# A change to a kernel

A Trainium2 kernel in Tile for eight cores. Each change is traced through the code before it is run; then its result is given, and at the end why.

## The inputs

From the reference program:

~~~python
kernel_name = 'mk_prb_d1_jaxref_r8_249ffe'
~~~

The reference program's inputs, by name, type and shape, before any split over the cores:

~~~text
L0_attn_u: bfloat16 [2, 2048, 128]
L0_attn_in_proj_w: bfloat16 [642, 128]
L0_attn_conv_w: bfloat16 [384, 1, 4]
L0_attn_conv_b: bfloat16 [384]
L0_attn_dt_bias: bfloat16 [2]
L0_attn_A_log: bfloat16 [2]
L0_attn_D_param: bfloat16 [2]
L0_attn_norm_w: bfloat16 [256]
L0_attn_out_proj_w: bfloat16 [128, 256]
L0_ffn_gate_w: bfloat16 [8, 128]
L0_ffn_w1: bfloat16 [8, 341, 128]
L0_ffn_w2: bfloat16 [8, 341, 128]
L0_ffn_w3: bfloat16 [8, 128, 341]
~~~

## The kernel

This version passes the check below. Lines that stand in the diff are not repeated here, as marked.

~~~python
import numpy as np
import concourse.bass as bass
from concourse import mybir
BF = mybir.dt.bfloat16
F32 = mybir.dt.float32
ACT = mybir.ActivationFunctionType
# ... lines 7 to 13 stand in the diff
        "L0_ffn_w2": (ALL, None, None),
        "L0_ffn_w3": (ALL, None, None),
    }
def core_table():
    t = np.zeros((8, 128, 8), np.float32)
    for r in range(8):
        j = r % 4
        t[r, :, 0] = 1.0 if j > 0 else 0.0
        t[r, :, 1] = 1.0 if j > 0 else 0.0
        t[r, :, 2] = 1.0 if j > 1 else 0.0
        t[r, :, 3] = 1.0 if j > 2 else 0.0
        t[r, :, 4] = 1.0 - t[r, :, 2]
        t[r, :, 5] = 1.0 - t[r, :, 3]
    return t
def kernel(tc, ins, outs):
    nc = tc.nc
    pe, dve, act, pool, sp = nc.tensor, nc.vector, nc.scalar, nc.gpsimd, nc.sync
    u = ins["L0_attn_u"].rearrange("b l d -> (b l) d")
    ins = {k: (v[tuple(slice(None) for _ in v.shape)]) for k, v in ins.items()}
# ... lines 33 to 77 stand in the diff
        wo = sb.tile([128, 256], BF, name="wo")
# ... lines 79 to 90 stand in the diff
        pool.affine_select(out=identf[:], in_=onesf[:], pattern=[[1, 128]], compare_op=ALU.is_equal, fill=0.0, base=0, channel_multiplier=-1)
        upf = sb.tile([128, 128], F32, name="upf")
# ... lines 93 to 100 stand in the diff
            t = sb.tile([128, 4], F32, name="rst")
            dve.tensor_scalar(out=x[:], in0=src, scalar1=eps, scalar2=None, op0=ALU.add)
            dve.tensor_scalar(out=g[:], in0=x[:].bitcast(mybir.dt.int32), scalar1=1, scalar2=None, op0=ALU.logical_shift_right)
            dve.tensor_scalar(out=y[:].bitcast(mybir.dt.int32), in0=g[:], scalar1=-1.0, scalar2=float(0x5F3759DF), op0=ALU.mult, op1=ALU.add)
            for _ in range(3):
# ... lines 106 to 155 stand in the diff
        act.activation(out=rstd[:], in_=mv[:, :, 1], func=ACT.Sqrt, bias=epst[:])
        dve.reciprocal(out=rstd[:], in_=rstd[:])
        dve.tensor_tensor(out=rstd[:, 4:5], in0=rstd[:, 4:5], in1=tab[:, 0:1], op=ALU.mult)
# ... lines 159 to 196 stand in the diff
            ag = rot.tile([128, 4, 128], F32, name="ag", tag="ag", bufs=2)
            dve.tensor_tensor(out=ag[:], in0=prv, in1=cum[:, h, :].unsqueeze(2).broadcast_to([128, 4, 128]), op=ALU.subtract)
# ... lines 199 to 244 stand in the diff
        R = sb.tile([128, 3, 128], F32, name="R")
        pay = sb.tile([128, 130], BF, name="pay")
        dve.tensor_copy(R[:, 0, :], psS[:, 0:128])
        for i in range(1, 4):
            dst = R[:, i, :] if i < 3 else pay[:, 0:128]
            dve.scalar_tensor_tensor(out=dst, in0=R[:, i - 1, :], scalar=Ec[:, i, 127:128], in1=psS[:, i * 128:(i + 1) * 128], op0=ALU.mult, op1=ALU.add)
        pp = sb.tile([128, 3], F32, name="pp")
        dve.tensor_copy(pp[:, 0:1], Ec[:, 0, 127:128])
        for i in range(1, 3):
            dve.tensor_tensor(out=pp[:, i:i + 1], in0=pp[:, i - 1:i], in1=Ec[:, i, 127:128], op=ALU.mult)
        dve.tensor_tensor(out=pay[:, 128:130].bitcast(F32), in0=pp[:, 2:3], in1=Ec[:, 3, 127:128], op=ALU.mult)
        sall = sb.tile([128, 8, 130], BF, name="sall")
# ... lines 257 to 321 stand in the diff
        cf = sb.tile([128, 4], F32, name="cf")
        dve.tensor_scalar(out=cf[:, 3:4], in0=selD[:, 1, :], scalar1=tab[:, 2:3], scalar2=tab[:, 4:5], op0=ALU.mult, op1=ALU.add)
        dve.tensor_scalar(out=cf[:, 2:3], in0=selD[:, 2, :], scalar1=tab[:, 3:4], scalar2=tab[:, 5:6], op0=ALU.mult, op1=ALU.add)
        dve.tensor_scalar(out=cf[:, 1:2], in0=cf[:, 2:3], scalar1=tab[:, 2:3], scalar2=None, op0=ALU.mult)
        dve.tensor_scalar(out=cf[:, 0:1], in0=cf[:, 2:3], scalar1=cf[:, 3:4], scalar2=tab[:, 1:2], op0=ALU.mult, op1=ALU.mult)
        sin = sb.tile([128, 128], F32, name="sin")
        dve.tensor_scalar(out=sin[:], in0=sel[:, 0, 0:128], scalar1=cf[:, 0:1], scalar2=None, op0=ALU.mult)
        dve.scalar_tensor_tensor(out=sin[:], in0=sel[:, 1, 0:128], scalar=cf[:, 1:2], in1=sin[:], op0=ALU.mult, op1=ALU.add)
        dve.scalar_tensor_tensor(out=sin[:], in0=sel[:, 2, 0:128], scalar=tab[:, 3:4], in1=sin[:], op0=ALU.mult, op1=ALU.add)
        stot = sb.tile([128, 4, 128], BF, name="stot")
        dve.tensor_copy(stot[:, 0, :], sin[:])
        for i in range(1, 4):
            dve.scalar_tensor_tensor(out=stot[:, i, :], in0=sin[:], scalar=pp[:, i - 1:i], in1=R[:, i - 1, :], op0=ALU.mult, op1=ALU.add)
# ... lines 335 to 395 stand in the diff
~~~

## The check

Each version is built for the chip and then run in the instruction-level simulator with its race detector on. The run must end, and the outputs must be finite and agree with the reference within bounds. A version can fail by a data race, a semaphore race, a deadlock, NaN or inf, wrong values, a read of memory that it has not written, or a refusal by the build. The simulator fills memory that was never written with NaN and refuses most reads of bytes that still belong to an earlier tile. Tile gives a tile its slot at its first write; tiles of one tag take their slots in the order in which the code first writes them, while other ready work may be reordered; a deadlock over slots is found when the kernel is built.

## Change 1, to the kernel above

~~~diff
--- before.py
+++ after.py
@@ -7,7 +7,7 @@
 ALU = mybir.AluOpType
 ALL = ("core_a", "core_b", "hbm")
 GROUPS = [list(range(8))]
-M3 = (128, 128, 85)
+M3 = (113, 113, 115)
 def input_shard_spec():
     return {
         "L0_ffn_w1": (ALL, None, None),
@@ -33,45 +33,49 @@
     win = ins["L0_attn_in_proj_w"]
     pid = nc.partition_id()
     table = nc.inline_tensor(core_table(), name="core_table")
+    AP = bass.AP
     with (
         tc.sbuf_pool(name="sb", bufs=1) as sb,
         tc.sbuf_pool(name="rot", bufs=3) as rot,
         tc.psum_pool(name="ps", bufs=1) as ps,
+        tc.manual_schedule(engines={mybir.EngineType.Activation}),
     ):
-        def mt(name):
-            return ps.tile([128, 512], F32, name=name, tag="m", bufs=3)
-        def mtb(name):
-            return ps.tile([128, 1024], BF, name=name, tag="m", bufs=3)
-        wn = sb.tile([128, 5, 128], BF, name="wn")
-        act.dma_start(out=wn[:], in_=win[0:640, :].rearrange("(j p) c -> p j c", p=128))
+        def bank(name, tag="m"):
+            return ps.tile([128, 512], F32, name=name, tag=tag, bufs={"m": 3, "h1": 2, "h2": 2, "acc": 1}[tag])
+        def bankb(name, tag="m"):
+            return ps.tile([128, 1024], BF, name=name, tag=tag, bufs={"m": 3, "h1": 2, "h2": 2, "acc": 1}[tag])
+        def bcast_row(ap1d, n):
+            return ap1d.unsqueeze(0).broadcast_to([128, n])
+        alog = sb.tile([128, 2], BF, name="alog")
+        act.dma_start(out=alog[:], in_=bcast_row(ins["L0_attn_A_log"], 2))
+        wx = sb.tile([128, 3, 128], BF, name="wx")
+        act.dma_start(out=wx[:], in_=win[256:640, :].rearrange("(p j) c -> p j c", j=3))
         cw = sb.tile([128, 3, 4], BF, name="cw")
-        act.dma_start(out=cw[:], in_=ins["L0_attn_conv_w"].rearrange("(j p) o k -> p j (o k)", p=128))
-        dg = sb.tile([10, 128], BF, name="dg")
-        act.dma_start(out=dg[0:2, :], in_=win[640:642, :])
-        act.dma_start(out=dg[2:10, :], in_=ins["L0_ffn_gate_w"][:, :])
+        act.dma_start(out=cw[:], in_=ins["L0_attn_conv_w"].rearrange("(p j) o k -> p j (o k)", j=3))
         us = sb.tile([128, 5, 128], BF, name="us")
         pool.memset(us[:, 4, :], 0.0)
-        sp.dma_start(out=us[:, 0:4, :], in_=u[bass.ds(pid * 512, 512), :].rearrange("(i p) c -> p i c", p=128))
+        sp.dma_start(out=us[:, 0:4, :].rearrange("p (h j) c -> p h (j c)", h=2), in_=u[bass.ds(pid * 512, 512), :].rearrange("(h p j) c -> p h (j c)", h=2, j=2))
         sp.dma_start(out=us[0:3, 4, :], in_=u[bass.ds(((pid + 7) % 8) * 512 + 509, 3), :])
         tab = sb.tile([128, 8], F32, name="tab")
         sp.dma_start(out=tab[:], in_=table[bass.ds(pid, 1), :, :].rearrange("o p k -> p (o k)"))
-        w1n = sb.tile([128, 3, 128], BF, name="w1n")
-        w2n = sb.tile([128, 3, 128], BF, name="w2n")
+        dg = sb.tile([10, 128], BF, name="dg")
+        pool.dma_start(out=dg[0:2, :], in_=win[640:642, :])
+        pool.dma_start(out=dg[2:10, :], in_=ins["L0_ffn_gate_w"][:, :])
+        wz = sb.tile([128, 2, 128], BF, name="wz")
+        sp.dma_start(out=wz[:], in_=win[0:256, :].rearrange("(p j) c -> p j c", j=2))
+        w1n = sb.tile([115, 3, 128], BF, name="w1n")
+        w2n = sb.tile([115, 3, 128], BF, name="w2n")
         w3n = sb.tile([128, 341], BF, name="w3n")
         for dst, src in ((w1n, ins["L0_ffn_w1"]), (w2n, ins["L0_ffn_w2"])):
-            act.dma_start(out=dst[:, 0:2, :], in_=src[0, 0:256, :].rearrange("(j p) c -> p j c", p=128))
-            act.dma_start(out=dst[0:85, 2, :], in_=src[0, 256:341, :])
-        act.dma_start(out=w3n[:], in_=ins["L0_ffn_w3"][0, :, :])
-        def bcast_row(ap1d, n):
-            return ap1d.unsqueeze(0).broadcast_to([128, n])
-        alog = sb.tile([128, 2], BF, name="alog")
-        sp.dma_start(out=alog[:], in_=bcast_row(ins["L0_attn_A_log"], 2))
+            win3 = AP(tensor=src.tensor, offset=src.offset, ap=[[128, 115], [113 * 128, 3], [1, 128]])
+            sp.dma_start(out=dst[:], in_=win3)
+        sp.dma_start(out=w3n[:], in_=ins["L0_ffn_w3"][0, :, :])
+        dtb = sb.tile([1, 2], BF, name="dtb")
+        pool.dma_start(out=dtb[:], in_=ins["L0_attn_dt_bias"].unsqueeze(0))
+        cbr = sb.tile([1, 384], BF, name="cbr")
+        pool.dma_start(out=cbr[:], in_=ins["L0_attn_conv_b"].unsqueeze(0))
         dpar = sb.tile([128, 2], BF, name="dpar")
         sp.dma_start(out=dpar[:], in_=bcast_row(ins["L0_attn_D_param"], 2))
-        dtb = sb.tile([1, 2], BF, name="dtb")
-        sp.dma_start(out=dtb[:], in_=ins["L0_attn_dt_bias"].unsqueeze(0))
-        cbr = sb.tile([1, 384], BF, name="cbr")
-        sp.dma_start(out=cbr[:], in_=ins["L0_attn_conv_b"].unsqueeze(0))
         cbc = sb.tile([128, 1], BF, name="cbc")
         for h in range(2):
             sp.dma_start(out=cbc[h * 64:(h + 1) * 64, :], in_=ins["L0_attn_conv_b"][320:384].unsqueeze(1))
@@ -79,12 +83,12 @@
         sp.dma_start(out=wo[:], in_=ins["L0_attn_out_proj_w"][:, :])
         nw = sb.tile([128, 2], BF, name="nw")
         sp.dma_start(out=nw[:], in_=ins["L0_attn_norm_w"].rearrange("(h p) -> p h", p=128))
-        up = sb.tile([128, 4, 128], BF, name="up")
-        sp.dma_start(out=up[:], in_=u[bass.ds(pid * 512, 512), :].rearrange("(p j) c -> p j c", j=4))
+        onesb = sb.tile([128, 512], BF, name="onesb")
+        dve.memset(onesb[:], 1.0)
         onesf = sb.tile([128, 128], F32, name="onesf")
         dve.memset(onesf[:], 1.0)
-        onesb = sb.tile([128, 512], BF, name="onesb")
-        dve.memset(onesb[:], 1.0)
+        epst = sb.tile([128, 1], F32, name="epst")
+        dve.memset(epst[:], 1e-5)
         identb = sb.tile([128, 128], BF, name="identb")
         pool.affine_select(out=identb[:], in_=onesb[:, 0:128], pattern=[[1, 128]], compare_op=ALU.is_equal, fill=0.0, base=0, channel_multiplier=-1)
         identf = sb.tile([128, 128], F32, name="identf")
@@ -93,8 +97,9 @@
         pool.affine_select(out=upf[:], in_=onesf[:], pattern=[[1, 128]], compare_op=ALU.is_ge, fill=0.0, base=0, channel_multiplier=-1)
         iota = sb.tile([128, 8], F32, name="iota")
         pool.iota(iota[:], pattern=[[1, 8]], base=0, channel_multiplier=0, allow_small_or_imprecise_dtypes=True)
-        epst = sb.tile([128, 1], F32, name="epst")
-        dve.memset(epst[:], 1e-5)
+        warm = bank("warm")
+        for _ in range(7):
+            pe.matmul(warm[:], lhsT=onesb[:, 0:128], rhs=onesb[:], start=True, stop=True)
         def rsqrt(y, src, eps):
             x = sb.tile([128, 4], F32, name="rsx")
             g = sb.tile([128, 4], mybir.dt.int32, name="rsg")
@@ -106,50 +111,16 @@
                 dve.tensor_tensor(out=t[:], in0=y[:], in1=y[:], op=ALU.mult)
                 dve.scalar_tensor_tensor(out=t[:], in0=t[:], scalar=-0.5, in1=x[:], op0=ALU.mult, op1=ALU.mult)
                 dve.scalar_tensor_tensor(out=y[:], in0=t[:], scalar=1.5, in1=y[:], op0=ALU.add, op1=ALU.mult)
+        aneg = sb.tile([128, 2], F32, name="aneg")
+        act.activation(out=aneg[:], in_=alog[:], func=ACT.Exp)
+        dve.tensor_scalar(out=aneg[:], in0=aneg[:], scalar1=-1.0, scalar2=None, op0=ALU.mult)
         wk = sb.tile([128, 3, 4, 128], BF, name="wk")
         for j in range(3):
-            for k in range(4):
-                dve.tensor_scalar(out=wk[:, j, k, :], in0=wn[:, 2 + j, :], scalar1=cw[:, j, k:k + 1], scalar2=0.5, op0=ALU.mult, op1=ALU.mult)
-        wT = sb.tile([128, 2, 1024], BF, name="wT")
-        for hf in range(2):
-            pt = mtb("ptw")
-            for kk in range(2):
-                for j in range(3):
-                    o = kk * 384 + j * 128
-                    pe.transpose(pt[:, o:o + 128], wk[:, j, hf * 2 + kk, :], identb[:])
-            if hf == 0:
-                for j in range(2):
-                    pe.transpose(pt[:, 768 + j * 128:896 + j * 128], wn[:, j, :], identb[:])
-                dve.tensor_copy(wT[:, 0, :], pt[:])
-            else:
-                pe.transpose(pt[:, 768:778], dg[:, :], identb[0:10, 0:10])
-                dve.tensor_copy(wT[:, 1, 0:778], pt[:, 0:778])
-        def tap(k, lo, hi):
-            return wT[:, k // 2, (k % 2) * 384 + lo:(k % 2) * 384 + hi]
-        wall = []
-        wsend = []
-        for j in range(3):
-            m = M3[j]
-            ws = sb.tile([128, 2 * m + 128], BF, name=f"ws{j}")
-            pt = mtb("ptf")
-            pe.transpose(pt[:, 0:m], w1n[0:m, j, :], identb[0:m, 0:m])
-            pe.transpose(pt[:, 128:128 + m], w2n[0:m, j, :], identb[0:m, 0:m])
-            pe.transpose(pt[0:m, 256:384], w3n[:, j * 128:j * 128 + m], identb[:])
-            if m < 128:
-                pool.memset(ws[64:128, 2 * m:2 * m + 128], 0.0)
-            src = pt[:, 0:256].rearrange("p (a b) -> p a b", a=2)[:, :, 0:m]
-            dve.tensor_copy(ws[:, 0:2 * m].rearrange("p (a b) -> p a b", a=2), src)
-            act.copy(ws[0:m, 2 * m:2 * m + 128], pt[0:m, 256:384])
-            wsend.append(ws)
-        for j in range(3):
-            wall.append(sb.tile([128, 8, 2 * M3[j] + 128], BF, name=f"wall{j}"))
-        with tc.collective(replica_groups=GROUPS, shared_outs=[w[:] for w in wall], sems=3) as cc:
-            for j in range(3):
-                inc = cc.remote_dma_broadcast_einops(wall[j][:], wsend[j][:], remote_sem=cc.sems[j], repeat="R p f -> S p R f")
-                cc.wait_inc(cc.sems[j], inc, acquire=[wall[j][:]])
+            (pool if j == 2 else dve).tensor_tensor(
+                out=wk[:, j], in0=wx[:, j, :].unsqueeze(1).broadcast_to([128, 4, 128]), in1=cw[:, j, :].unsqueeze(2).broadcast_to([128, 4, 128]), op=ALU.mult)
         st6 = sb.tile([128, 5, 6], F32, name="st6")
         mv = sb.tile([128, 5, 2], F32, name="mv")
-        for i in range(5):
+        for i in (0, 1, 2, 3, 4):
             dve.bn_stats(st6[:, i, :], us[:, i, :])
             dve.bn_aggr(mv[:, i, :], st6[:, i, :])
         rstd = sb.tile([128, 5], F32, name="rstd")
@@ -159,38 +130,72 @@
         xn = sb.tile([128, 5, 128], BF, name="xn")
         for i in (4, 0, 1, 2, 3):
             dve.tensor_scalar(out=xn[:, i, :], in0=us[:, i, :], scalar1=mv[:, i, 0:1], scalar2=rstd[:, i:i + 1], op0=ALU.subtract, op1=ALU.mult)
-        ptu = mtb("ptu")
+        ptu = bankb("ptu")
         for i in range(4):
             pe.transpose(ptu[:, i * 128:(i + 1) * 128], us[:, i, :], identb[:])
+        wT = sb.tile([128, 4, 384], BF, name="wT")
+        wzT = sb.tile([128, 256], BF, name="wzT")
+        dgT = sb.tile([128, 10], BF, name="dgT")
+        ptz = bankb("ptz", "acc")
+        for j in range(2):
+            pe.transpose(ptz[:, j * 128:(j + 1) * 128], wz[:, j, :], identb[:])
+        pe.transpose(ptz[:, 256:266], dg[:, :], identb[0:10, 0:10])
         uT = sb.tile([128, 512], BF, name="uT")
+        act.copy(dgT[:], ptz[:, 256:266])
         act.copy(uT[:], ptu[:, 0:512])
-        ptx = mtb("ptx")
+        for hf in range(2):
+            pt = bankb("ptw", "h1")
+            for kk in range(2):
+                for j in range(3):
+                    o = kk * 384 + j * 128
+                    pe.transpose(pt[:, o:o + 128], wk[:, j, hf * 2 + kk, :], identb[:])
+            act.copy(wT[:, hf * 2:hf * 2 + 2, :].rearrange("c k (p j) -> c k j p", j=3), pt[:, 0:768].rearrange("c (k j p) -> c k j p", k=2, j=3))
+        ptx = bankb("ptx")
         pe.transpose(ptx[:, 512:516], xn[0:4, 4, :], identb[0:4, 0:4])
         for i in range(4):
             pe.transpose(ptx[:, i * 128:(i + 1) * 128], xn[:, i, :], identb[:])
-        xT = sb.tile([128, 515], BF, name="xT")
-        act.copy(xT[:, 0:3], ptx[:, 512:515])
-        dve.tensor_copy(xT[:, 3:515], ptx[:, 0:512])
-        pdt = mt("pdt")
+        xT = sb.tile([128, 516], BF, name="xT")
+        dve.tensor_copy(xT[:, 1:4], ptx[:, 512:515])
+        for h in range(2):
+            dve.tensor_copy(xT[:, 4 + h * 256:260 + h * 256].rearrange("c (p j) -> c j p", j=2), ptx[:, h * 256:(h + 1) * 256].rearrange("c (j p) -> c j p", j=2))
+        wall = []
+        wsend = []
+        for j in range(3):
+            m = M3[j]
+            ws = sb.tile([128, 2 * m + 128], BF, name=f"ws{j}")
+            pt = bankb("ptf", "h2")
+            pe.transpose(pt[:, 0:m], w1n[0:m, j, :], identb[0:m, 0:m])
+            pe.transpose(pt[:, 128:128 + m], w2n[0:m, j, :], identb[0:m, 0:m])
+            pe.transpose(pt[0:m, 256:384], w3n[:, j * 113:j * 113 + m], identb[:])
+            pool.memset(ws[96:128, 2 * m:2 * m + 128], 0.0)
+            src = pt[:, 0:256].rearrange("p (a b) -> p a b", a=2)[:, :, 0:m]
+            act.copy(ws[:, 0:2 * m].rearrange("p (a b) -> p a b", a=2), src)
+            act.copy(ws[0:m, 2 * m:2 * m + 128], pt[0:m, 256:384])
+            wsend.append(ws)
+        for j in range(3):
+            wall.append(sb.tile([128, 8, 2 * M3[j] + 128], BF, name=f"wall{j}"))
+        with tc.collective(replica_groups=GROUPS, shared_outs=[w[:] for w in wall], sems=3) as cc:
+            for j in range(3):
+                inc = cc.remote_dma_broadcast_einops(wall[j][:], wsend[j][:], remote_sem=cc.sems[j], repeat="R p f -> S p R f")
+                cc.wait_inc(cc.sems[j], inc, acquire=[wall[j][:]])
+        pdt = bank("pdt")
         pdv = pdt[:, 0:8].rearrange("p (h i) -> p h i", h=2)
         for i in range(4):
-            pe.matmul(pdv[:, :, i], lhsT=xT[:, 3 + i * 128:131 + i * 128], rhs=wT[:, 1, 768:770], start=True, stop=False)
+            pe.matmul(pdv[:, :, i], lhsT=xT[:, 4 + i * 128:132 + i * 128], rhs=dgT[:, 0:2], start=True, stop=False)
             pe.matmul(pdv[:, :, i], lhsT=onesb[0:1, 0:128], rhs=dtb[:], start=False, stop=True)
         dt = sb.tile([128, 2, 4], F32, name="dt")
         act.activation(out=dt[:], in_=pdv, func=ACT.Softplus)
-        aneg = sb.tile([128, 2], F32, name="aneg")
-        act.activation(out=aneg[:], in_=alog[:], func=ACT.Exp)
         dtA = sb.tile([128, 2, 4], F32, name="dtA")
-        for h in range(2):
-            dve.tensor_scalar(out=dtA[:, h, :], in0=dt[:, h, :], scalar1=aneg[:, h:h + 1], scalar2=-1.0, op0=ALU.mult, op1=ALU.mult)
-        pcum = mt("pcum")
+        dve.tensor_tensor(out=dtA[:], in0=dt[:], in1=aneg[:].unsqueeze(2).broadcast_to([128, 2, 4]), op=ALU.mult)
+        pcum = bank("pcum")
         pe.matmul(pcum[:, 0:8], lhsT=upf[:], rhs=dtA[:].rearrange("p h i -> p (h i)"), start=True, stop=True)
         cum = sb.tile([128, 2, 4], F32, name="cum")
         dve.tensor_copy(cum[:], pcum[:, 0:8].rearrange("p (h i) -> p h i", h=2))
         L = sb.tile([128, 2, 4, 128], BF, name="L")
+        Ld = sb.tile([128, 2, 4, 128], BF, name="Ld")
         Ec = sb.tile([128, 4, 128], F32, name="Ec")
         for h in range(2):
-            pr = mt("pr")
+            pr = bank("pr")
             prv = pr[:].rearrange("p (i t) -> p i t", i=4)
             for i in range(4):
                 pe.matmul(prv[:, i, :], lhsT=cum[:, h, i:i + 1].broadcast_to([128, 128]), rhs=identf[:], start=True, stop=True)
@@ -199,46 +204,86 @@
             act.activation(out=Ec[h * 64:(h + 1) * 64], in_=prv[h * 64:(h + 1) * 64], func=ACT.Exp)
             act.activation(out=L[:, h], in_=ag[:], func=ACT.Exp)
             pool.affine_select(out=L[:, h], in_=L[:, h], pattern=[[0, 4], [1, 128]], compare_op=ALU.is_ge, fill=0.0, base=0, channel_multiplier=-1)
+            pool.tensor_tensor(out=Ld[:, h], in0=L[:, h], in1=dt[:, h, :].unsqueeze(2).broadcast_to([128, 4, 128]), op=ALU.mult)
+        pg = bank("pg")
+        pgv = pg[:, 0:32].rearrange("p (i e) -> p i e", i=4)
+        for i in range(4):
+            pe.matmul(pgv[:, i, :], lhsT=uT[:, i * 128:(i + 1) * 128], rhs=dgT[:, 2:10], start=True, stop=True)
+        pe.matmul(pg[:, 32:40], lhsT=onesb[:, 0:128], rhs=dgT[:, 2:10], start=True, stop=True)
+        gs = sb.tile([128, 8], F32, name="gs")
+        dve.tensor_copy(gs[:], pg[:, 32:40])
+        lg = sb.tile([128, 4, 8], F32, name="lg")
+        dve.tensor_tensor(out=lg[:], in0=gs[:].unsqueeze(1).broadcast_to([128, 4, 8]), in1=mv[:, 0:4, 0].unsqueeze(2).broadcast_to([128, 4, 8]), op=ALU.mult)
+        dve.tensor_tensor(out=lg[:], in0=pgv, in1=lg[:], op=ALU.subtract)
+        dve.tensor_tensor(out=lg[:], in0=lg[:], in1=rstd[:, 0:4].unsqueeze(2).broadcast_to([128, 4, 8]), op=ALU.mult)
+        m8 = sb.tile([128, 4, 8], F32, name="m8")
+        ix = sb.tile([128, 4, 8], mybir.dt.uint32, name="ix")
+        for i in range(4):
+            dve.max(out=m8[:, i, :], in_=lg[:, i, :])
+        for i in range(4):
+            dve.max_index(out=ix[:, i, :], in_max=m8[:, i, :], in_values=lg[:, i, :])
+        ed = sb.tile([128, 4], F32, name="ed")
+        dve.tensor_tensor(out=ed[:], in0=m8[:, :, 1], in1=m8[:, :, 0], op=ALU.subtract)
+        act.activation(out=ed[:], in_=ed[:], func=ACT.Exp)
+        ixf = sb.tile([128, 4, 2], F32, name="ixf")
+        dve.tensor_copy(ixf[:], ix[:, :, 0:2])
+        oh = sb.tile([128, 2, 4, 8], F32, name="oh")
+        for k in range(2):
+            dve.tensor_tensor(out=oh[:, k], in0=iota[:].unsqueeze(1).broadcast_to([128, 4, 8]), in1=ixf[:, :, k].unsqueeze(2).broadcast_to([128, 4, 8]), op=ALU.is_equal)
+        tw = sb.tile([128, 2, 4], F32, name="tw")
+        dve.tensor_scalar(out=tw[:, 1], in0=ed[:], scalar1=1.0, scalar2=None, op0=ALU.add)
+        dve.reciprocal(out=tw[:, 0], in_=tw[:, 1])
+        dve.tensor_tensor(out=tw[:, 1], in0=ed[:], in1=tw[:, 0], op=ALU.mult)
+        for k in range(2):
+            dve.tensor_tensor(out=oh[:, k], in0=oh[:, k], in1=tw[:, k].unsqueeze(2).broadcast_to([128, 4, 8]), op=ALU.mult)
+        route = sb.tile([128, 4, 8], BF, name="route")
+        dve.tensor_tensor(out=route[:], in0=oh[:, 0], in1=oh[:, 1], op=ALU.add)
+        ptr = bankb("ptr")
+        for i in range(4):
+            pe.transpose(ptr[0:8, i * 128:(i + 1) * 128], route[:, i, :], identb[:])
+        rT = sb.tile([8, 512], BF, name="rT")
+        for h in range(2):
+            dve.tensor_copy(rT[:, h * 256:(h + 1) * 256].rearrange("c (p j) -> c j p", j=2), ptr[0:8, h * 256:(h + 1) * 256].rearrange("c (j p) -> c j p", j=2))
+        Rb = sb.tile([128, 8, 512], BF, name="Rb")
+        xrT = sb.tile([128, 8, 512], BF, name="xrT")
+        for e in range(8):
+            sp.dma_start(out=Rb[:, e, :], in_=rT[e:e + 1, :].broadcast_to([128, 512]))
+        for e in range(8):
+            dve.tensor_tensor(out=xrT[:, e, :], in0=xT[:, 4:516], in1=Rb[:, e, :], op=ALU.mult)
         xB = sb.tile([128, 4, 320], BF, name="xB")
-        cbh = sb.tile([1, 384], BF, name="cbh")
-        dve.tensor_scalar(out=cbh[:], in0=cbr[:], scalar1=0.5, scalar2=None, op0=ALU.mult)
-        for i in range(4):
-            px = mt("px")
+        for i in range(4):
+            px = bank("px", "h1" if i < 2 else "h2")
             for k in range(4):
-                pe.matmul(px[:, 0:320], lhsT=xT[:, i * 128 + k:i * 128 + k + 128], rhs=tap(k, 0, 320), start=(k == 0), stop=False)
-            pe.matmul(px[:, 0:320], lhsT=onesb[0:1, 0:128], rhs=cbh[:, 0:320], start=False, stop=True)
-            th = rot.tile([128, 320], BF, name="th", tag="th")
-            act.activation(out=th[:], in_=px[:, 0:320], func=ACT.Tanh)
-            dve.scalar_tensor_tensor(out=xB[:, i, :], in0=th[:], scalar=1.0, in1=px[:, 0:320], op0=ALU.add, op1=ALU.mult)
+                pe.matmul(px[:, 0:320], lhsT=xT[:, i * 128 + k + 1:i * 128 + k + 129], rhs=wT[:, k, 0:320], start=(k == 0), stop=False)
+            pe.matmul(px[:, 0:320], lhsT=onesb[0:1, 0:128], rhs=cbr[:, 0:320], start=False, stop=True)
+            act.activation(out=xB[:, i, :], in_=px[:, 0:320], func=ACT.Silu)
         c2w = sb.tile([128, 4, 2, 64], BF, name="c2w")
+        for a in range(2):
+            pool.tensor_copy(c2w[:, :, a, :], wT[:, :, 320:384])
+        pc = bank("pc", "acc")
         for k in range(4):
-            dve.tensor_copy(c2w[:, k], tap(k, 320, 384).unsqueeze(1).broadcast_to([128, 2, 64]))
-        pc = mt("pc")
-        for k in range(4):
-            pe.matmul(pc[:], lhsT=c2w[:, k].rearrange("p a b -> p (a b)"), rhs=xT[:, k:k + 512], start=(k == 0), stop=(k == 3))
-        cbc2 = sb.tile([128, 1], F32, name="cbc2")
-        dve.tensor_scalar(out=cbc2[:], in0=cbc[:], scalar1=0.5, scalar2=None, op0=ALU.mult)
-        thc = sb.tile([128, 512], BF, name="thc")
-        act.activation(out=thc[:], in_=pc[:], func=ACT.Tanh, bias=cbc2[:])
-        cv = sb.tile([128, 512], BF, name="cv")
-        dve.tensor_scalar(out=cv[:], in0=pc[:], scalar1=cbc2[:], scalar2=None, op0=ALU.add)
+            pe.matmul(pc[:], lhsT=c2w[:, k].rearrange("p a b -> p (a b)"), rhs=xT[:, k + 1:k + 513], start=(k == 0), stop=(k == 3))
+        cbf = sb.tile([128, 1], F32, name="cbf")
+        pool.tensor_copy(cbf[:], cbc[:])
         C2 = sb.tile([128, 512], BF, name="C2")
-        dve.scalar_tensor_tensor(out=C2[:], in0=thc[:], scalar=1.0, in1=cv[:], op0=ALU.add, op1=ALU.mult)
+        act.activation(out=C2[:], in_=pc[:], func=ACT.Silu, bias=cbf[:])
         CE = sb.tile([128, 512], BF, name="CE")
-        dve.tensor_tensor(out=CE[:], in0=C2[:], in1=Ec[:].rearrange("p i t -> p (i t)"), op=ALU.mult)
-        ptb = mtb("ptb")
+        pool.tensor_tensor(out=CE[:], in0=C2[:], in1=Ec[:].rearrange("p i t -> p (i t)"), op=ALU.mult)
+        sz = sb.tile([128, 2, 512], BF, name="sz")
+        act.copy(wzT[:].rearrange("c (p j) -> c j p", j=2), ptz[:, 0:256].rearrange("c (j p) -> c j p", j=2))
+        for h in range(2):
+            pz = bank("pz")
+            pe.matmul(pz[:], lhsT=wzT[:, h * 128:(h + 1) * 128], rhs=xT[:, 4:516], start=True, stop=True)
+            act.activation(out=sz[:, h, :], in_=pz[:], func=ACT.Silu)
+        ptb = bankb("ptb")
         for i in range(4):
             pe.transpose(ptb[0:64, i * 128:(i + 1) * 128], xB[:, i, 256:320], identb[:])
         BT = sb.tile([64, 512], BF, name="BT")
         dve.tensor_copy(BT[:], ptb[0:64, 0:512])
-        w = sb.tile([128, 2, 4], F32, name="w")
-        dve.tensor_tensor(out=w[:], in0=dt[:], in1=L[:, :, :, 127], op=ALU.mult)
         Bw = sb.tile([128, 4, 2, 64], BF, name="Bw")
-        xdt = sb.tile([128, 4, 2, 128], BF, name="xdt")
-        for i in range(4):
-            for h in range(2):
-                dve.tensor_scalar(out=Bw[:, i, h, :], in0=xB[:, i, 256:320], scalar1=w[:, h, i:i + 1], scalar2=None, op0=ALU.mult)
-        psS = mt("psS")
+        for h in range(2):
+            pool.tensor_tensor(out=Bw[:, :, h, :], in0=xB[:, :, 256:320], in1=Ld[:, h, :, 127].unsqueeze(2).broadcast_to([128, 4, 64]), op=ALU.mult)
+        psS = bank("psS")
         for i in range(4):
             for h in range(2):
                 pe.matmul(psS[h * 64:(h + 1) * 64, i * 128:(i + 1) * 128], lhsT=Bw[:, i, h, :], rhs=xB[:, i, h * 128:(h + 1) * 128], start=True, stop=True)
@@ -257,65 +302,15 @@
         with tc.collective(replica_groups=GROUPS, shared_outs=[sall[:]], sems=1) as cc:
             inc = cc.remote_dma_broadcast_einops(sall[:], pay[:], remote_sem=cc.sems[0], repeat="R p f -> S p R f")
             cc.wait_inc(cc.sems[0], inc, acquire=[sall[:]])
-        pg = mt("pg")
-        pgv = pg[:, 0:32].rearrange("p (i e) -> p i e", i=4)
-        for i in range(4):
-            pe.matmul(pgv[:, i, :], lhsT=uT[:, i * 128:(i + 1) * 128], rhs=wT[:, 1, 770:778], start=True, stop=True)
-        pe.matmul(pg[:, 32:40], lhsT=onesb[:, 0:128], rhs=wT[:, 1, 770:778], start=True, stop=True)
-        gs = sb.tile([128, 8], F32, name="gs")
-        dve.tensor_copy(gs[:], pg[:, 32:40])
-        lg = sb.tile([128, 4, 8], F32, name="lg")
-        dve.tensor_tensor(out=lg[:], in0=gs[:].unsqueeze(1).broadcast_to([128, 4, 8]), in1=mv[:, 0:4, 0].unsqueeze(2).broadcast_to([128, 4, 8]), op=ALU.mult)
-        dve.tensor_tensor(out=lg[:], in0=pgv, in1=lg[:], op=ALU.subtract)
-        dve.tensor_tensor(out=lg[:], in0=lg[:], in1=rstd[:, 0:4].unsqueeze(2).broadcast_to([128, 4, 8]), op=ALU.mult)
-        m8 = sb.tile([128, 4, 8], F32, name="m8")
-        ix = sb.tile([128, 4, 8], mybir.dt.uint32, name="ix")
-        for i in range(4):
-            dve.max(out=m8[:, i, :], in_=lg[:, i, :])
-            dve.max_index(out=ix[:, i, :], in_max=m8[:, i, :], in_values=lg[:, i, :])
-        ixf = sb.tile([128, 4, 2], F32, name="ixf")
-        dve.tensor_copy(ixf[:], ix[:, :, 0:2])
-        tw = sb.tile([128, 4, 2], F32, name="tw")
-        ed = sb.tile([128, 4], F32, name="ed")
-        dve.tensor_tensor(out=ed[:], in0=m8[:, :, 1], in1=m8[:, :, 0], op=ALU.subtract)
-        act.activation(out=ed[:], in_=ed[:], func=ACT.Exp)
-        dve.tensor_scalar(out=tw[:, :, 1], in0=ed[:], scalar1=1.0, scalar2=None, op0=ALU.add)
-        dve.reciprocal(out=tw[:, :, 0], in_=tw[:, :, 1])
-        dve.tensor_tensor(out=tw[:, :, 1], in0=ed[:], in1=tw[:, :, 0], op=ALU.mult)
-        oh = sb.tile([128, 4, 2, 8], F32, name="oh")
-        for i in range(4):
-            dve.tensor_tensor(out=oh[:, i], in0=iota[:].unsqueeze(1).broadcast_to([128, 2, 8]), in1=ixf[:, i, :].unsqueeze(2).broadcast_to([128, 2, 8]), op=ALU.is_equal)
-            dve.tensor_tensor(out=oh[:, i], in0=oh[:, i], in1=tw[:, i, :].unsqueeze(2).broadcast_to([128, 2, 8]), op=ALU.mult)
-        route = sb.tile([128, 4, 8], F32, name="route")
-        dve.tensor_tensor(out=route[:], in0=oh[:, :, 0, :], in1=oh[:, :, 1, :], op=ALU.add)
-        xr = sb.tile([128, 4, 8, 128], BF, name="xr")
-        for i in range(4):
-            pool.tensor_tensor(out=xr[:, i], in0=xn[:, i, :].unsqueeze(1).broadcast_to([128, 8, 128]), in1=route[:, i, :].unsqueeze(2).broadcast_to([128, 8, 128]), op=ALU.mult)
-        xrT = []
-        for e2 in range(4):
-            ptr = mtb("ptr")
-            for ee in range(2):
-                for i in range(4):
-                    o = ee * 512 + i * 128
-                    pe.transpose(ptr[:, o:o + 128], xr[:, i, e2 * 2 + ee, :], identb[:])
-            t = sb.tile([128, 2, 512], BF, name=f"xrT{e2}")
-            act.copy(t[:].rearrange("p a b -> p (a b)"), ptr[:])
-            xrT.append(t)
-        pgm = mt("pgm")
+        pgm = bank("pgm")
         for i in range(4):
             pe.matmul(pgm[:, i * 128:(i + 1) * 128], lhsT=BT[:, i * 128:(i + 1) * 128], rhs=C2[0:64, i * 128:(i + 1) * 128], start=True, stop=True)
         DI = sb.tile([128, 2, 128], BF, name="DI")
-        Mt = sb.tile([128, 2, 512], BF, name="Mt")
-        for h in range(2):
-            dve.tensor_scalar(out=DI[:, h, :], in0=identb[:], scalar1=dpar[:, h:h + 1], scalar2=None, op0=ALU.mult)
-            dve.tensor_tensor(out=Mt[:, h, :], in0=L[:, h].rearrange("p i t -> p (i t)"), in1=pgm[:], op=ALU.mult)
-            for i in range(4):
-                dve.tensor_scalar(out=xdt[:, i, h, :], in0=xB[:, i, h * 128:(h + 1) * 128], scalar1=dt[:, h, i:i + 1], scalar2=None, op0=ALU.mult)
-        sz = sb.tile([128, 2, 512], BF, name="sz")
-        for h in range(2):
-            pz = mt("pz")
-            pe.matmul(pz[:], lhsT=wT[:, 0, 768 + h * 128:896 + h * 128], rhs=xT[:, 3:515], start=True, stop=True)
-            act.activation(out=sz[:, h, :], in_=pz[:], func=ACT.Silu)
+        Mt = sb.tile([128, 2, 4, 128], BF, name="Mt")
+        for h in range(2):
+            pool.tensor_tensor(out=DI[:, h, :], in0=identb[:], in1=dpar[:, h:h + 1].broadcast_to([128, 128]), op=ALU.mult)
+            dve.tensor_tensor(out=Mt[:, h], in0=Ld[:, h], in1=pgm[:].rearrange("p (i t) -> p i t", i=4), op=ALU.mult)
+            pool.tensor_tensor(out=Mt[:, h], in0=Mt[:, h], in1=DI[:, h, :].unsqueeze(1).broadcast_to([128, 4, 128]), op=ALU.add)
         sel = sb.tile([128, 3, 130], BF, name="sel")
         dve.tensor_copy(sel[:], sall[:, bass.ds((pid // 4) * 4, 3), :])
         selD = sel[:, :, 128:130].bitcast(F32)
@@ -335,61 +330,66 @@
         yg = sb.tile([128, 2, 512], BF, name="yg")
         sq = sb.tile([128, 2, 512], BF, name="sq")
         for h in range(2):
-            py = mt("py")
+            py = bank("py")
+            hs = slice(h * 64, (h + 1) * 64)
             for i in range(4):
                 o = py[:, i * 128:(i + 1) * 128]
-                pe.matmul(o, lhsT=xdt[:, i, h, :], rhs=Mt[:, h, i * 128:(i + 1) * 128], start=True, stop=False)
-                pe.matmul(o, lhsT=xB[:, i, h * 128:(h + 1) * 128], rhs=DI[:, h, :], start=False, stop=False)
-                hs = slice(h * 64, (h + 1) * 64)
+                pe.matmul(o, lhsT=xB[:, i, h * 128:(h + 1) * 128], rhs=Mt[:, h, i, :], start=True, stop=False)
                 pe.matmul(o, lhsT=stot[hs, i, :], rhs=CE[hs, i * 128:(i + 1) * 128], start=False, stop=True)
             dve.tensor_tensor(out=yg[:, h, :], in0=py[:], in1=sz[:, h, :], op=ALU.mult)
             pool.tensor_tensor(out=sq[:, h, :], in0=yg[:, h, :], in1=yg[:, h, :], op=ALU.mult)
         nw16 = sb.tile([128, 2], F32, name="nw16")
-        dve.tensor_scalar(out=nw16[:], in0=nw[:], scalar1=16.0, scalar2=None, op0=ALU.mult)
+        pool.tensor_scalar(out=nw16[:], in0=nw[:], scalar1=16.0, scalar2=None, op0=ALU.mult)
         woT = sb.tile([128, 2, 128], BF, name="woT")
-        pto = mtb("pto")
+        pto = bankb("pto")
         for h in range(2):
             pe.transpose(pto[:, h * 128:(h + 1) * 128], wo[:, h * 128:(h + 1) * 128], identb[:])
             dve.tensor_scalar(out=woT[:, h, :], in0=pto[:, h * 128:(h + 1) * 128], scalar1=nw16[:, h:h + 1], scalar2=None, op0=ALU.mult)
-        pss = mt("pss")
-        pm = mt("pm")
-        ygv = yg[:].rearrange("p h (t j) -> p h j t", j=4)
-        sqv = sq[:].rearrange("p h (t j) -> p h j t", j=4)
-        for j in range(4):
+        pss = bank("pss")
+        pm = bank("pm")
+        ygv = yg[:].rearrange("p h (q t j) -> p h q j t", q=2, j=2)
+        sqv = sq[:].rearrange("p h (q t j) -> p h q j t", q=2, j=2)
+        for i in range(4):
             for h in range(2):
-                pe.matmul(pss[:, j:j + 1], lhsT=sqv[:, h, j, :], rhs=onesb[:, 0:1], start=(h == 0), stop=(h == 1))
-        for j in range(4):
+                pe.matmul(pss[:, i:i + 1], lhsT=sqv[:, h, i // 2, i % 2, :], rhs=onesb[:, 0:1], start=(h == 0), stop=(h == 1))
+        for i in range(4):
             for h in range(2):
-                pe.matmul(pm[:, j * 128:(j + 1) * 128], lhsT=ygv[:, h, j, :], rhs=woT[:, h, :], start=(h == 0), stop=(h == 1))
+                pe.matmul(pm[:, i * 128:(i + 1) * 128], lhsT=ygv[:, h, i // 2, i % 2, :], rhs=woT[:, h, :], start=(h == 0), stop=(h == 1))
         rr = sb.tile([128, 4], F32, name="rr")
         rsqrt(rr, pss[:, 0:4], 256e-5)
         t1 = sb.tile([128, 4, 128], F32, name="t1")
-        for j in range(4):
-            dve.scalar_tensor_tensor(out=t1[:, j, :], in0=pm[:, j * 128:(j + 1) * 128], scalar=rr[:, j:j + 1], in1=up[:, j, :], op0=ALU.mult, op1=ALU.add)
+        for i in range(4):
+            dve.scalar_tensor_tensor(out=t1[:, i, :], in0=pm[:, i * 128:(i + 1) * 128], scalar=rr[:, i:i + 1], in1=us[:, i, :], op0=ALU.mult, op1=ALU.add)
         acc = ps.tile([128, 4, 128], F32, name="acc", tag="acc", bufs=1)
-        n = 0
-        for j in range(3):
-            m = M3[j]
-            for e in range(8):
+        o = outs[0].rearrange("b l d -> (b l) d").rearrange("(r h p j) c -> h p r (j c)", r=8, h=2, j=2)
+        for hf in range(2):
+            xs = xT[:, 4 + hf * 256:260 + hf * 256]
+            n = 0
+            for j in range(3):
+                m = M3[j]
                 wv = wall[j]
-                p1 = ps.tile([128, 512], F32, name="p1", tag="h1", bufs=2)
-                p2 = ps.tile([128, 512], F32, name="p2", tag="h2", bufs=2)
-                pe.matmul(p1[0:m, :], lhsT=wv[:, e, 0:m], rhs=xT[:, 3:515], start=True, stop=True)
-                pe.matmul(p2[0:m, :], lhsT=wv[:, e, m:2 * m], rhs=xrT[e // 2][:, e % 2, :], start=True, stop=True)
-                s1 = rot.tile([128, 512], BF, name="s1", tag="s1")
-                act.activation(out=s1[0:m, :], in_=p1[0:m, :], func=ACT.Silu)
-                a = rot.tile([128, 512], BF, name="a", tag="a")
-                dve.tensor_tensor(out=a[0:m, :], in0=s1[0:m, :], in1=p2[0:m, :], op=ALU.mult)
-                av = a[:].rearrange("p (t j) -> p j t", j=4)
                 for q in range(4):
-                    pe.matmul(acc[:, q, :], lhsT=av[0:m, q, :], rhs=wv[0:m, e, 2 * m:2 * m + 128], start=(n == 0 and q == 0), stop=(n == 23), skip_group_check=True)
-                n += 1
-        res = sb.tile([128, 4, 128], BF, name="res")
-        dve.tensor_tensor(out=res[:], in0=t1[:], in1=acc[:], op=ALU.add)
-        big = sb.tile([128, 8, 512], BF, name="big")
-        with tc.collective(replica_groups=GROUPS, shared_outs=[big[:]], sems=1) as cc:
-            inc = cc.remote_dma_broadcast_einops(big[:], res[:].rearrange("p j c -> p (j c)"), remote_sem=cc.sems[0], repeat="R p f -> S p R f")
-            cc.wait_inc(cc.sems[0], inc, acquire=[big[:]])
-        o = outs[0].rearrange("b l d -> (b l) d").rearrange("(r p j) c -> p r (j c)", r=8, j=4)
-        for q in range(4):
-            (sp if q % 2 == 0 else act).dma_start(out=o[:, 2 * q:2 * q + 2, :], in_=big[:, 2 * q:2 * q + 2, :])
+                    p1 = bank("p1", "h1")
+                    p2 = bank("p2", "h2")
+                    for e2 in range(2):
+                        pe.matmul(p1[0:m, e2 * 256:(e2 + 1) * 256], lhsT=wv[:, 2 * q + e2, 0:m], rhs=xs, start=True, stop=True)
+                    for e2 in range(2):
+                        pe.matmul(p2[0:m, e2 * 256:(e2 + 1) * 256], lhsT=wv[:, 2 * q + e2, m:2 * m], rhs=xrT[:, 2 * q + e2, hf * 256:(hf + 1) * 256], start=True, stop=True)
+                    s1 = rot.tile([128, 512], BF, name="s1", tag="s1")
+                    act.activation(out=s1[0:m, :], in_=p1[0:m, :], func=ACT.Silu)
+                    a = rot.tile([128, 512], BF, name="a", tag="a")
+                    dve.tensor_tensor(out=a[0:m, :], in0=s1[0:m, :], in1=p2[0:m, :], op=ALU.mult)
+                    av = a[:].rearrange("p (e t j) -> p e j t", e=2, j=2)
+                    for e2 in range(2):
+                        for jj in range(2):
+                            pe.matmul(acc[:, hf * 2 + jj, :], lhsT=av[0:m, e2, jj, :], rhs=wv[0:m, 2 * q + e2, 2 * m:2 * m + 128],
+                                      start=(n == 0), stop=(n >= 46), skip_group_check=True)
+                            n += 1
+            res = sb.tile([128, 2, 128], BF, name=f"res{hf}")
+            dve.tensor_tensor(out=res[:], in0=t1[:, 2 * hf:2 * hf + 2], in1=acc[:, 2 * hf:2 * hf + 2], op=ALU.add)
+            big = sb.tile([128, 8, 256], BF, name=f"big{hf}")
+            with tc.collective(replica_groups=GROUPS, shared_outs=[big[:]], sems=1) as cc:
+                inc = cc.remote_dma_broadcast_einops(big[:], res[:].rearrange("p j c -> p (j c)"), remote_sem=cc.sems[0], repeat="R p f -> S p R f")
+                cc.wait_inc(cc.sems[0], inc, acquire=[big[:]])
+            for q in range(2):
+                sp.dma_start(out=o[hf][:, 4 * q:4 * q + 4, :], in_=big[:, 4 * q:4 * q + 4, :])
~~~

### Trace

1. Hunks in order.
- `M3` becomes (113, 113, 115).
- Loads: `wx`, `cw`, `wz` take "(p j)" row orders, `us` a two-half token order, `w1n`/`w2n` a hand-built AP. Loads move between queues and `up` goes.
- `tc.manual_schedule(engines={mybir.EngineType.Activation})` is added. `mt`/`mtb` become `bank`/`bankb`, with tags m 3, h1 2, h2 2, acc 1.
- Seven `warm` matmuls on tag m. `wk` is built by broadcast products without the 0.5.
- `wT`, `wzT`, `dgT` are split; new `ptz` is on tag acc; `xT` is 516 wide. The weight broadcast moves down.
- `Ld` is added on pool. The router moves up, with `rT`, `Rb`, `xrT` replacing `xr`.
- Conv uses Silu directly; `pc` goes to tag acc; the `wzT` copy and `pz` move up.
- `Mt` absorbs `DI`; `xdt` goes.
- The output and expert loops split into halves `hf`.

2. PSUM space. Tags m, h1, h2 and acc sum to 3+2+2+1 = 8 banks of 2 KiB. `bankb` is 1024 × 2 = 2048 bytes and `bank` is 512 × 4 = 2048 bytes, so each tile is one bank and all eight are used. The space fits, but the single acc slot must now be handed from `ptz` to `pc` to `acc`.

3. Expert weight slices. `ap=[[128, 115], [113 * 128, 3], [1, 128]]` reads row p + 113j. For j=0 the rows are 0 to 114, for j=2 they are 226 to 340, the last of 341. The overlap is only in a source, which the Trainium skill (DMA: Bandwidth & Descriptors) allows to repeat. `w3n[:, j * 113:j * 113 + m]` gives 0..113, 113..226 and 226..341. Every slice agrees with `M3`.

4. Are all bytes of `ws` written before the broadcast? `act.copy(ws[:, 0:2 * m]...)` covers 128 partitions, since both transposes write `pt[:, 0:m]` and `pt[:, 128:128 + m]` in full. `pool.memset(ws[96:128, 2 * m:2 * m + 128], 0.0)` covers partitions 96 to 127, and the later copy covers 0 to m-1, with m at least 113. The union is 0 to 127, so no NaN is sent.

5. Token order. `us[p, 2h+j]` holds token 256h + 2p + j. `xT[:, 4 + h * 256:260 + h * 256].rearrange("c (p j) -> c j p", j=2)` puts it at column 4 + 256h + 2p + j. The halo goes to columns 1 to 3. Column 0 stays unwritten; is it read? The smallest read is `i * 128 + k + 1` = 1 and the largest end is 384+3+129 = 516. It is never read.
`rT` uses the same interleave, so `xrT` lines up with `xT[:, 4:516]`. The output view `(r h p j)` matches `t1` and `ygv`.

6. Channel order. `wx[p, j]` is row 256 + 3p + j, and `cw` uses the same order. The `wT` copy writes "c k (p j)" from "k j p", so columns return to channel order. Dropping 0.5 matches replacing the tanh form by `func=ACT.Silu` with unscaled `cbr` and `cbf`. `aneg` is negated once, so `dtA` keeps its sign. `Ld` carries dt on the partition that holds the source token, and `Mt` = Ld·pgm + DI multiplied by xB equals the former two products.

7. Pool operands. The new pool operations read `wx`, `cw`, `L`, `dt`, `C2`, `Ec`, `xB`, `Ld`, `identb`, `dpar`, `Mt`: all SBUF. Products that read `pgm` or `py` are on dve. The rule that GpSimd cannot touch PSUM is kept.

8. The acc slot, first tile. `ptz = bankb("ptz", "acc")` is first written by its transposes of `wz`. It has two readers: `act.copy(dgT[:], ptz[:, 256:266])`, placed right after, and `act.copy(wzT[:].rearrange("c (p j) -> c j p", j=2), ptz[:, 0:256]...)`, placed far below, inside the conv section after `CE`. The slot is released only after both.

9. The acc slot, second tile. `pc = bank("pc", "acc")` is first written by `pe.matmul(pc[:], lhsT=c2w[:, k]..., start=(k == 0), stop=(k == 3))`, whose code stands before the `wzT` copy. With `bufs` of 1, the k=0 matmul can start only when `ptz` is released, that is, after the `wzT` copy on ACT.

10. Can the `wzT` copy run early? Its data are ready as soon as the transposes of `wz` end. If ACT could be reordered, it would be hoisted and the slot freed. But the new `tc.manual_schedule(engines={mybir.EngineType.Activation})` names exactly this engine, so its instructions stay as written. The written ACT order is: `dgT`, `uT`, two `wT` copies, six `ws` copies, Softplus, the `Ec`/`L` Exps, `ed`, four `xB` Silus, then `act.activation(out=C2[:], in_=pc[:], func=ACT.Silu, bias=cbf[:])`, then the `wzT` copy.

11. The cycle. `C2` waits for the four `pc` matmuls; the first of these waits for the acc slot; the slot waits for the `wzT` copy; the copy stands behind `C2` on ACT. ScalarE's queue is strict FIFO by the Trainium skill (TensorE: Matmul & The Clock Gate), so the hardware would not let the copy pass either. Could another slot serve `pc`? `bufs={"m": 3, "h1": 2, "h2": 2, "acc": 1}[tag]` gives one. Does anything else free `ptz`? Only its readers do. The cycle stays open with no escape.

12. Other tags under the fixed ACT order. h1: two `ptw` are read by the `wT` copies, then two `px` by Silu; order agrees. h2: three `ptf` drained by the `ws` copies, the third reusing the first's slot after its copies; then two `px`. m: `warm` has no reader, `ptu` is read by `uT`, `ptx` by dve, `pdt` by Softplus, each `pr` by `Ec` and dve, and so on in code order. No second cycle appears.

13. The final accumulation. Per `hf`, n runs 0 to 47; n=0 has start true, n=1 finds cleared bits and overwrites column jj=1, and n=46, 47 stop. At hf=1 the start clears bits, not the data, and the hf=0 columns were already read by `res0` earlier in code order. Sound.

14. Weighing. Arithmetic, shapes and written bytes close. The acc slot does not: `ptz`'s last reader follows `C2` on an engine held to code order, while `C2` needs the tile that takes `ptz`'s place. The remaining doubt is whether `manual_schedule` holds the order strictly; its definition is not printed. If it does, the cycle exists on every schedule and is met when slots are assigned, at build. The forecast is a deadlock.

Verdict before the run: it deadlocks (chance of passing: 8 in 100).

### Result

The version deadlocked.

~~~text
concourse.bass_interp.DeadlockException: Deadlock detected!
Tile pc_414 (needed by I-415, InstMatmult from kernel.py::265) is waiting for a slot of tag 'acc' of pool 'ps' (bufs=1); all of that tag's slots are held by ptz_207.
Tile p1_597 (needed by I-599, InstMatmult from kernel.py::375) is waiting for a slot of tag 'h1' of pool 'ps' (bufs=2); all of that tag's slots are held by p1_569, p1_583.
Tile p2_598 (needed by I-601, InstMatmult from kernel.py::377) is waiting for a slot of tag 'h2' of pool 'ps' (bufs=2); all of that tag's slots are held by p2_570, p2_584.
If the tiles on a line above must be live at the same time, raise bufs= for their tag or give some of them another tag.
Core 0, ins I-416, InstMatmult from kernel.py::265 deadlocked waiting for instruction I-415, InstMatmult from kernel.py::265 to start in instruction I-416
Core 0, ins I-417, InstMatmult from kernel.py::265 deadlocked waiting for instruction I-416, InstMatmult from kernel.py::265 to start in instruction I-417
Core 0, ins I-422, InstActivation from kernel.py::269 deadlocked waiting for instruction I-418, InstMatmult from kernel.py::265 to complete in instruction I-422
Core 0, ins I-424, InstTensorTensor from kernel.py::271 deadlocked waiting for instruction I-422, InstActivation from kernel.py::269 to complete in instruction I-424
Core 0, ins I-426, InstTensorCopy from kernel.py::273 deadlocked waiting for instruction I-422, InstActivation from kernel.py::269 to start in instruction I-426
Core 0, ins I-428, InstMatmult from kernel.py::276 deadlocked waiting for instruction I-426, InstTensorCopy from kernel.py::273 to complete in instruction I-428
Core 0, ins I-429, InstActivation from kernel.py::277 deadlocked waiting for instruction I-428, InstMatmult from kernel.py::276 to complete in instruction I-429
Core 0, ins I-429, InstActivation from kernel.py::277 deadlocked waiting for instruction I-426, InstTensorCopy from kernel.py::273 to start in instruction I-429
[cut]
~~~

## Trying a fix

Step 11 of the trace already found this cycle: `pc_414`, needed by I-415, waits for the one `acc` slot held by `ptz_207`, whose last reader, the `wzT` copy, stands behind the `C2` activation I-422. That copy must precede `C2`; beside `dgT` its data are ready.

~~~diff
--- before.py
+++ after.py
@@ -143,4 +143,5 @@
         uT = sb.tile([128, 512], BF, name="uT")
         act.copy(dgT[:], ptz[:, 256:266])
+        act.copy(wzT[:].rearrange("c (p j) -> c j p", j=2), ptz[:, 0:256].rearrange("c (j p) -> c j p", j=2))
         act.copy(uT[:], ptu[:, 0:512])
         for hf in range(2):
@@ -271,5 +272,4 @@
         pool.tensor_tensor(out=CE[:], in0=C2[:], in1=Ec[:].rearrange("p i t -> p (i t)"), op=ALU.mult)
         sz = sb.tile([128, 2, 512], BF, name="sz")
-        act.copy(wzT[:].rearrange("c (p j) -> c j p", j=2), ptz[:, 0:256].rearrange("c (j p) -> c j p", j=2))
         for h in range(2):
             pz = bank("pz")
~~~

Both readers of `ptz` now stand before every ACT instruction that needs `pc`, so `acc` passes from `ptz` to `pc`, and after `C2` to `acc`. No tile or byte is added, and PSUM stays at 8 banks. The copy waits for the `wz` load and transposes, none of which needs a later ACT result. The `p1` and `p2` lines should go too. A race or a wrong value that the deadlock hid remains possible. Chance of passing: 88 in 100.

The patched version was refused by the build.

~~~text
AssertionError: AP partition dimension must have nonzero step
ant_traceback:   File "test.py", line 546, in test_kernel
_ret = kernel(tc, ins, outs)
File "kernel.py", line 251, in kernel
sp.dma_start(out=Rb[:, e, :], in_=rT[e:e + 1, :].broadcast_to([128, 512]))
I-367:  SP DMACopy wait:S[DVE_88]>=58 wait:S[DMAHW7_88]>=16 out=[sym_ap(Rb_365)] in=[sym_ap(rT_362)] queue=qSPDynamicHW mode=Copy oob_is_err=True cce_op=AluOpType.bypass single_packet=False ant_dge_precooked=False  update:S[DMAHW7_88]+=16 layer=timed_kernel
~~~

### A second try, on top of the first

The run shows no deadlock: the first fault is gone, and one that it hid now shows. The message names I-367, the SP DMA `sp.dma_start(out=Rb[:, e, :], in_=rT[e:e + 1, :].broadcast_to([128, 512]))`, added by the change. `rT` is an SBUF tile of 8 partitions; its one-row slice is broadcast over 128, so dim 0 of the source becomes step 0, count 128, which the assertion forbids. By the Trainium skill (SBUF — State Buffer) partitions come from dim 0 alone. The printed `bcast_row` sources are inputs, and other SBUF broadcasts repeat free dims. Each row must still reach all 128 partitions. A matmul does that: `identb[0:8, e:e + 1]`, repeated along its free dim as `cum` already is, selects row e of `rT` for 128 output partitions. The product can read PSUM on dve, so `Rb` goes.

~~~diff
--- before.py
+++ after.py
@@ -246,10 +246,9 @@
         for h in range(2):
             dve.tensor_copy(rT[:, h * 256:(h + 1) * 256].rearrange("c (p j) -> c j p", j=2), ptr[0:8, h * 256:(h + 1) * 256].rearrange("c (j p) -> c j p", j=2))
-        Rb = sb.tile([128, 8, 512], BF, name="Rb")
         xrT = sb.tile([128, 8, 512], BF, name="xrT")
         for e in range(8):
-            sp.dma_start(out=Rb[:, e, :], in_=rT[e:e + 1, :].broadcast_to([128, 512]))
-        for e in range(8):
-            dve.tensor_tensor(out=xrT[:, e, :], in0=xT[:, 4:516], in1=Rb[:, e, :], op=ALU.mult)
+            prb = bank("prb")
+            pe.matmul(prb[:], lhsT=identb[0:8, e:e + 1].broadcast_to([8, 128]), rhs=rT[:], start=True, stop=True)
+            dve.tensor_tensor(out=xrT[:, e, :], in0=xT[:, 4:516], in1=prb[:], op=ALU.mult)
         xB = sb.tile([128, 4, 320], BF, name="xB")
         for i in range(4):
~~~

The selector has one 1 among 8 rows, so each output is exactly the bf16 route value, and no access pattern repeats a partition. Each product is 512 fp32 columns, one bank. Eight more tiles pass through the 3 slots of `m`, each freed by its dve product; those need `ed`, which ACT reaches before the `pz` readers, so no cycle forms. A later refusal, a race or a wrong value may still be hidden. Chance of passing: 83 in 100.

The patched version passed the check.

The run confirms both repairs together for the check, not on a chip. They cure both faults. The first patch had no passing run alone. Given up are the eight SP loads into `Rb`: eight matmuls take turns on the three `m` slots. "That copy must precede `C2`" is too strong: `pc` on tag `m`, as before the change, would also break that cycle. No other printed DMA repeats an SBUF partition.

## Why change 1 failed

Two rules decide the case. The first comes from the code, and the message bears it out: with one slot and a fixed ACT order, the earlier tile's last reader may not be written behind an instruction that needs the later tile. In the kernel before the change, no tile shared tag `acc` with `acc`, `pc` was on tag `m`, and no `manual_schedule` was there. The deadlock's `h1` and `h2` lines are likely consequences, since the Silu that drains `p1` is also on ACT.

The second comes from the assertion: an SBUF source's partition dimension needs a nonzero step, so a DMA may not spread one row by repeating the partition. Before the change, `xr` was formed with tokens on the partitions, and `route[:, i, :]` was repeated only along free dims. The change put experts on the partitions of `rT`, so each row then had to be spread over 128 partitions.

On a chip. The build stops while the instructions are being ordered, so no program exists and nothing reaches a chip.

The trace in hindsight. Steps 8 to 11 decided the first result: the late reader of `ptz`, the single acc slot, and the fixed ACT order. Recounted: 3+2+2+1 = 8 banks, rows up to 340 of 341, columns 1 to 515 (slice end 516), and 3 × 4 × 2 × 2 = 48 accumulating matmuls per half, all as traced.

One clause of step 1 is false: it says that the `wzT` copy moves up. Before the change the z columns were copied early, in `dve.tensor_copy(wT[:, 0, :], pt[:])`; the change moves that copy down and onto ACT, which makes it the late reader. Steps 8 to 11 place it rightly. Step 10's list opens "The written ACT order is: `dgT`, `uT`", leaving out the `aneg` Exp and the `rstd` Sqrt written earlier; step 7's list leaves out `wT`, `cbc`, `nw` and `DI`, all SBUF. Neither omission touches the cycle.

Step 14's doubt about `manual_schedule` rested on an unprinted definition; the first message, in which the `wzT` copy waits for the Silu to start, settles it for this case. But its "Arithmetic, shapes and written bytes close" went too far. Step 5 checked only the column order of `rT`, and no step tested the load that spreads one of its rows over 128 partitions. That second fault showed once the deadlock was gone.

To carry over. When a change fixes one engine's order and lets tiles share a tag with a single slot, list every reader of the earlier tile and check that, on the fixed engine, none is written after an instruction that needs the later tile. With more slots the same check holds between a tile and the later one that takes its slot. Then check every new broadcast of an SBUF tile: the build accepted those here that repeat a free dim, and refused the DMA source that repeats the partition.
